# A change to a kernel

A Trainium2 kernel in raw Bass. Each change is traced through the code before it is run; then its result is given, and at the end why.

## The inputs

From the reference program:

~~~python
kernel_name = 'mk_macaron_d1_jaxref_r8_7745a9'
~~~

The reference program's inputs, by name, type and shape:

~~~text
L0_attn_x: float32 [8, 1024, 128]
L0_attn_Wq: float32 [128, 128]
L0_attn_bq: float32 [128]
L0_attn_Wk: float32 [128, 128]
L0_attn_bk: float32 [128]
L0_attn_Wv: float32 [128, 128]
L0_attn_bv: float32 [128]
L0_attn_Wo: float32 [128, 128]
L0_attn_bo: float32 [128]
L0_ffn_wqkv: float32 [2, 128, 1536]
L0_ffn_q_scale: float32 [2, 64]
L0_ffn_k_scale: float32 [2, 64]
L0_ffn_wo: float32 [2, 512, 128]
L0_ffn_ln_g: float32 [2, 128]
L0_ffn_ln_b: float32 [2, 128]
L0_ffn_w1: float32 [2, 128, 682]
L0_ffn_b1: float32 [2, 682]
L0_ffn_w2: float32 [2, 341, 128]
L0_ffn_b2: float32 [2, 128]
~~~

## The kernel

This version passes the check below. Parts that the changes do not touch are left out, as marked.

~~~python
from contextlib import ExitStack
import numpy as np
import concourse.bass as bass
from concourse import mybir
F32 = mybir.dt.float32
BF16 = mybir.dt.bfloat16
ACT = mybir.ActivationFunctionType
ALU = mybir.AluOpType
AX_X = mybir.AxisListType.X
P = 128
HEADS, DH, WIN = 8, 64, 64
INNER = HEADS * DH
HALF = P // 2
DEPTH = 2
HID = int(P * 4 * 2 / 3)
HID_CHUNKS = [(c, min(P, HID - c)) for c in range(0, HID, P)]
GROUP = 4
GCOLS = GROUP * P
QK_SCALE = 8.0
MASKED = -1e30
HD1 = DH + 1
BANK = 512
KT = WIN + P
def rotary_tables(n):
    half = np.arange(0, DH, 2, dtype=np.float32)
# ... lines 26 to 31 left out
    cos, sin = np.cos(freqs), np.sin(freqs)
# ... lines 33 to 46 left out
def macaron(nc, x_in, wq_in, bq_in, wk_in, bk_in, wv_in, bv_in, wo_in, bo_in,
            wqkv_in, qs_in, ks_in, fwo_in, lng_in, lnb_in, w1_in, b1_in, w2_in, b2_in,
            rot_in, mask_in, id_in, out):
    B, N, D = x_in.shape
    MT = N // P
# ... lines 52 to 55 left out
    with ExitStack() as whole:
        def keep(name, shape, dt=F32):
            return whole.enter_context(nc.sbuf_tensor(name, shape, dt))
        X = keep("X", [P, NT, D])
        Y = keep("Y", [P, NT, D])
        ident = keep("ident", [P, P])
        neg_half = keep("neg_half", [P, 16])
        ones_row = keep("ones_row", [1, P])
        psum = whole.enter_context(nc.psum_tensor("psum", [P, 8 * BANK], F32))
# ... lines 65 to 69 left out
        def bank(i, lo=0, hi=BANK, rows=slice(0, P)):
            return psum[rows, i * BANK + lo:i * BANK + hi]
# ... lines 72 to 82 left out
def wait(engine, semaphore, value):
    if value is not None and not (isinstance(value, int) and value <= 0):
        engine.wait_ge(semaphore, value)
def load_and_constants(nc, sems, X, ident, neg_half, ones_row, x_rows, id_in, B, MT):
    with ExitStack() as ctx:
# ... lines 88 to 91 left out
        def _(sp):
            for b in range(B):
                sp.dma_start(X[:, b * MT:(b + 1) * MT, :], x_rows[b]).then_inc(loaded, 16)
            sp.dma_start(ident[:], id_in).then_inc(loaded, 16)
            sp.wait_ge(loaded, 16 * (B + 1))
        @block.vector
        def _(dve):
            nc.vector.memset(neg_half[:], -0.5).then_inc(consts, 1)
            nc.vector.memset(ones_row[:], 1.0).then_inc(consts, 1)
            dve.wait_ge(consts, 2)
def layer_norm(nc, sems, name, src, dst, neg_half, B, MT):
    with ExitStack() as ctx:
# ... lines 104 to 118 left out
        def _(dve):
# ... lines 120 to 129 left out
            def normalise(b):
                dve.wait_ge(rstd_done, b + 1)
                for m in range(MT):
                    nc.vector.tensor_scalar(dst[:, b * MT + m, :], src[:, b * MT + m, :],
                                            mean_var[:, b % 2, m, 0:1], rstd[:, b % 2, m:m + 1],
                                            ALU.subtract, ALU.mult).then_inc(normed, 1)
# ... lines 136 to 141 left out
def add_half(nc, sems, name, X, Y, B, MT, out_rows):
    with ExitStack() as ctx:
# ... lines 144 to 147 left out
        def _(dve):
            for b in range(B):
                xs, ys = (t[:, b * MT:(b + 1) * MT, :].rearrange("p m d -> p (m d)") for t in (X, Y))
                nc.vector.scalar_tensor_tensor(out=xs, in0=ys, scalar=0.5, in1=xs, op0=ALU.mult,
                                               op1=ALU.add).then_inc(added, 1)
# ... lines 153 to 160 left out
def feed_forward(nc, sems, call, Y, ident, neg_half, ones_row, psum, bank, B, MT,
# ... lines 162 to 166 left out
    with ExitStack() as ctx:
        sb = lambda n, s, dt=F32: ctx.enter_context(nc.sbuf_tensor(f"{name}{call}_{n}", s, dt))
        sem = lambda n: sems(f"{name}_{n}")
        wqkv = sb("wqkv", [P, 3 * INNER])
        wo = sb("wo", [P, INNER // P, P])
        w1 = sb("w1", [P, 2 * HID])
        w1g = sb("w1g", [P, 2 * HID])
        w2 = sb("w2", [P, len(HID_CHUNKS), P])
        b1 = sb("b1", [P, 2, len(HID_CHUNKS)])
        b1g = sb("b1g", [P, 2, len(HID_CHUNKS)])
        b2 = sb("b2", [1, P])
# ... lines 178 to 181 left out
        cos = sb("cos", [P, MT, 2, DH])
        sin = sb("sin", [P, MT, 2, DH])
        mask32 = sb("mask32", [P, 2, BANK])
        mask = sb("mask", [P, 2, BANK], BF16)
        zero_row = sb("zero_row", [1, HALF])
        ident16 = sb("ident16", [P, P], BF16)
        ystage = sb("ystage", [P, 4, P])
        hT = sb("hT", [P, MT * P + 1])
        sq = sb("sq", [P, 2 * INNER])
# ... lines 191 to 193 left out
        qkn = sb("qkn", [P, 2 * INNER])
        qk_cos = sb("qk_cos", [P, 2 * INNER])
        qk_sin = sb("qk_sin", [P, 2 * INNER])
        qkr = sb("qkr", [P, 2 * INNER])
        qT = sb("qT", [P, 2, 4, P])
        kT = sb("kT", [P, 2, 4, KT])
        v = sb("v", [P, 4, HEADS, HD1])
        vprev = sb("vprev", [P, 4, HEADS, HD1])
        neg_max = sb("neg_max", [P, HEADS])
        shifted = sb("shifted", [P, HEADS * P])
        probs = sb("probs", [P, HEADS * P])
        probsT = sb("probsT", [P, HEADS * P])
        rsum = sb("rsum", [P, HEADS])
        o = sb("o", [P, INNER])
        oT = sb("oT", [P, INNER])
        x1 = sb("x1", [P, MT, 3, HALF])
        stats = sb("stats", [P, GROUP, 6])
        half_even, mean, half_diff, half_diff_sq, spread, spread_eps = (
            sb(n, [P, GROUP]) for n in ("half_even", "mean", "half_diff", "half_diff_sq", "spread", "spread_eps"))
        var_eps = sb("var_eps", [P, GROUP])
        rstd = sb("rstd", [P, GROUP])
        z = sb("z", [P, GROUP, P])
        zT = sb("zT", [P, GCOLS])
# ... lines 217 to 229 stand in the diff
         var_ready eps_ready rstd_ready z_ready zT_psum zT_ready ag_psum gate_ready hid_ready
         mlp_ready y_ready""".split())
        W_DMAS = 9 + 4 * 0 + 2 * len(HID_CHUNKS)
        staged = [sem(f"staged{i}") for i in range(4)]
        vprev_ready = [sem(f"vprev_ready{i}") for i in range(4)]
        layer_over = sem("layer_over")
        x1_shifted = [sem(f"x1_shifted{i}") for i in range(2)]
        heads = lambda t: t.rearrange("p (h d) -> p h d", d=DH)
        FIRST, LAST = -3, NT + 3
        def layers(engine, start, slot, over=None):
            with engine.Fori(DEPTH * call, DEPTH * call + DEPTH) as l:
                start(l)
                def at(s, b, j):
                    def tile(d):
                        if b is None:
                            n = s + d
                            if not 0 <= n < NT:
                                return None
                            return Tile(n, l * NT + n, l * (NT // GROUP) + n // GROUP, l * B + n // MT, n % MT)
                        n = j + d
                        return Tile(b * MT + n, l * NT + b * MT + n,
                                    l * (NT // GROUP) + b * (MT // GROUP) + n // GROUP,
                                    l * B + b + n // MT, n % MT)
                    return tile
                for s in range(FIRST, MT):
                    slot(s % GROUP, at(s, None, None))
                with engine.Fori(1, B - 1) as b:
                    for j in range(MT):
                        slot(j % GROUP, at(None, b, j))
                for s in range(NT - MT, LAST):
                    slot(s % GROUP, at(s, None, None))
                engine.wait_ge(y_ready, (l + 1) * (NT // GROUP))
                if over is not None:
                    engine.sem_inc(over, 1)
        def before(t, k, times=1):
            local = t.row + 1 - k if isinstance(t.row, int) else 1
            return None if local <= 0 else times * (t.n + 1 - k)
        def group_before(t, k, times=1):
            local = t.row // GROUP + 1 - k if isinstance(t.row, int) else 1
            return None if local <= 0 else times * (t.g + 1 - k)
        block = ctx.enter_context(nc.Block())
        @block.sync
        def _(sp):
            sp.dma_start(rot[:], rot_in.rearrange("t (m p) d -> p t m d", p=P)).then_inc(consts_in, 16)
            sp.dma_start(mask32[:], mask_in.rearrange("t p c -> p t c")).then_inc(consts_in, 16)
            def start(l):
# ... lines 276 to 278 left out
                sp.dma_start(wqkv[:], wqkv_in[bass.ds(l - DEPTH * call, 1)].rearrange("o d n -> d (o n)")).then_inc(w_in, 16)
                sp.dma_start(wo[:], wo_in[bass.ds(l - DEPTH * call, 1)].rearrange("o (c p) n -> p (o c) n", p=P)).then_inc(w_in, 16)
# ... lines 281 to 288 left out
                sp.dma_start(b2[:], row(b2_in)).then_inc(w_in, 16)
                sp.dma_start(lng[:], row(lng_in).rearrange("o p -> p o")).then_inc(w_in, 16)
                sp.dma_start(lnb[:], row(lnb_in).rearrange("o p -> p o")).then_inc(w_in, 16)
            def slot(phase, tile):
                if t := tile(3):
                    row = t.row if isinstance(t.row, int) else sp.snap(t.row)
                    wait(sp, staged_T, before(t, 4))
                    sp.dma_start(ystage[:, t.m % 4, :], Y[:, bass.ds(row, 1), :]
                                 .rearrange("p o d -> p (o d)")).then_inc(staged[t.m % 4], 16)
                if t := tile(-1):
                    wait(sp, x1_ready, before(t, 0))
                    sp.dma_start(x1[1:P, t.m, 1, :], x1[0:P - 1, t.m, 2, :]).then_inc(x1_shifted[t.m // GROUP], 16)
                    if t.m:
                        sp.dma_start(x1[0:1, t.m, 1, :], x1[P - 1:P, t.m - 1, 2, :]).then_inc(x1_shifted[t.m // GROUP], 16)
                    else:
                        sp.dma_start(x1[0:1, 0, 1, :], zero_row[:]).then_inc(x1_shifted[t.m // GROUP], 16)
                if t := tile(2):
                    wait(sp, v_ready, before(t, 0))
                    sp.dma_start(vprev[WIN:P, t.m % 4], v[0:WIN, t.m % 4]).then_inc(vprev_ready[t.m % 4], 16)
                    lo = v[WIN:P, (t.m - 1) % 4] if t.m else v[0:WIN, 0]
                    sp.dma_start(vprev[0:WIN, t.m % 4], lo).then_inc(vprev_ready[t.m % 4], 16)
# ... lines 310 to 312 left out
        def _(pool):
            def slot(phase, tile):
                if phase == 1 and (t := tile(-5)):
                    pool.wait_ge(eps_ready, t.g + 1)
                    nc.gpsimd.tensor_tensor(rstd[:], var_eps[:], neg_half[:, 0:GROUP], ALU.pow).then_inc(rstd_ready, 1)
                if t := tile(2):
                    wait(pool, floor_ready, before(t, 0))
                    wait(pool, qkn_ready, before(t, 1))
                    nc.gpsimd.tensor_tensor(rnorm[:], ssq_floor[:], neg_half[:], ALU.pow).then_inc(rnorm_ready, 1)
                    wait(pool, qkn_ready, before(t, 0))
                    wait(pool, qkr_ready, before(t, 1))
                    x = qkn[:].rearrange("p (t h e d) -> p t h e d", t=2, h=HEADS, e=2)
                    y = qk_sin[:].rearrange("p (t h e d) -> p t h e d", t=2, h=HEADS, e=2)
                    s = sin[:, t.m].rearrange("p t (e d) -> p t e d", e=2)
                    for e in range(2):
                        nc.gpsimd.tensor_tensor(
                            y[:, :, :, e, :], x[:, :, :, 1 - e, :],
                            s[:, :, e, :].unsqueeze(2).to_broadcast([P, 2, HEADS, DH // 2]),
                            ALU.mult).then_inc(sin_ready, 1)
            def start(l):
                pool.wait_ge(tables_ready, 4 * l + 4)
            layers(pool, start, slot)
        @block.scalar
        def _(act):
            def start(l):
                act.wait_ge(b1_ready, 2 * l + 2)
            def slot(phase, tile):
                if phase == 2 and (t := tile(-6)):
                    act.wait_ge(zT_psum, t.g + 1)
                    wait(act, ag_psum, group_before(t, 1, 3))
# ... lines 343 to 358 stand in the diff
                        act.wait_ge(shifted_ready, 2 * t.n + i + 1)
# ... lines 360 to 378 stand in the diff
                    nc.scalar.copy(qT[:, t.m % 2].rearrange("p c n -> p (c n)"), bank(5)).then_inc(qkT_ready, 1)
# ... lines 380 to 391 stand in the diff
            nc.vector.memset(v[:, :, :, DH:HD1], 1.0).then_inc(consts_done, 1)
            nc.vector.memset(hT[HALF:P, 0:1], 0.0).then_inc(consts_done, 1)
            nc.vector.memset(zero_row[:], 0.0).then_inc(consts_done, 1)
            nc.vector.tensor_copy(ident16[:], ident[:]).then_inc(consts_done, 1)
            dve.wait_ge(consts_in, 32 * call + 32)
            nc.vector.tensor_copy(mask[:], mask32[:]).then_inc(consts_done, 1)
            def start(l):
                dve.wait_ge(scales_in, 32 * (l + 1))
                for t in range(2):
                    nc.vector.tensor_tensor(cos[:, :, t, :], rot[:, t], qks[:, t:t + 1, :].to_broadcast([P, MT, DH]),
                                            ALU.mult).then_inc(tables_ready, 1)
                for e in range(2):
                    for t in range(2):
                        lo, other = e * (DH // 2), (1 - e) * (DH // 2)
                        ins = nc.vector.tensor_tensor(
                            sin[:, :, t, lo:lo + DH // 2], rot[:, 2 + t, :, lo:lo + DH // 2],
                            qks[:, t:t + 1, other:other + DH // 2].to_broadcast([P, MT, DH // 2]), ALU.mult)
                        if e == 1:
                            ins.then_inc(tables_ready, 1)
                dve.wait_ge(w_in, 16 * 15 * (l + 1))
                nc.vector.tensor_scalar(w1g[:], w1[:], lng[:, 0:1], None, ALU.mult).then_inc(w1g_ready, 1)
                dve.wait_ge(b1_psum, l + 1)
                pb = bank(7, 0, 6).rearrange("p (h c) -> p h c", h=2)
                nc.vector.tensor_tensor(b1g[:, :, 0:2], b1[:, :, 0:2], pb[:, :, 0:2], ALU.add).then_inc(b1_ready, 1)
                last = HID_CHUNKS[-1][1]
# ... lines 417 to 422 stand in the diff
                    h = lambda k: x1[:, m0 + k, 0:2, :].rearrange("p a d -> p (a d)")
                    for k in range(GROUP):
                        nc.vector.bn_stats(stats[:, k, :], h(k)).then_inc(stats_ready, 1)
                    dve.wait_ge(stats_ready, GROUP * (t.g + 1))
                    me, se, mo, so = (stats[:, :, i] for i in (1, 2, 4, 5))
                    nc.vector.tensor_scalar(half_even[:], me, 0.5, None, ALU.mult).then_inc(var_ready, 1)
                    nc.vector.tensor_tensor(spread[:], se, so, ALU.add).then_inc(var_ready, 1)
                    dve.wait_ge(var_ready, 6 * t.g + 2)
                    nc.vector.scalar_tensor_tensor(out=mean[:], in0=mo, scalar=0.5, in1=half_even[:],
                                                   op0=ALU.mult, op1=ALU.add).then_inc(var_ready, 1)
                    nc.vector.scalar_tensor_tensor(out=half_diff[:], in0=mo, scalar=-0.5, in1=half_even[:],
                                                   op0=ALU.mult, op1=ALU.add).then_inc(var_ready, 1)
                    nc.vector.tensor_scalar(spread_eps[:], spread[:], 1.0 / P, 1e-5, ALU.mult, ALU.add).then_inc(var_ready, 1)
                    dve.wait_ge(var_ready, 6 * t.g + 5)
                    nc.vector.tensor_tensor(half_diff_sq[:], half_diff[:], half_diff[:], ALU.mult).then_inc(var_ready, 1)
                    dve.wait_ge(var_ready, 6 * t.g + 6)
                    nc.vector.tensor_tensor(var_eps[:], half_diff_sq[:], spread_eps[:], ALU.add).then_inc(eps_ready, 1)
                    wait(dve, zT_psum, group_before(t, 1))
                    dve.wait_ge(rstd_ready, t.g + 1)
                    for k in range(GROUP):
                        nc.vector.tensor_scalar(z[:, k, :], h(k), mean[:, k:k + 1], rstd[:, k:k + 1],
                                                ALU.subtract, ALU.mult).then_inc(z_ready, 1)
                if phase == 2 and (t := tile(-6)):
                    for c, (lo, size) in enumerate(HID_CHUNKS):
# ... lines 447 to 474 stand in the diff
                        dve.wait_ge(y_ready, t.g - 1)
                    nc.vector.tensor_tensor(
# ... lines 477 to 487 stand in the diff
                                            ALU.add).then_inc(ssq_ready, 1)
                    wait(dve, ssq_ready, before(t, 0))
                    wait(dve, rnorm_ready, before(t, 1))
                    nc.vector.tensor_scalar_max(ssq_floor[:], ssq[:], 1e-24).then_inc(floor_ready, 1)
                if t := tile(0):
                    wait(dve, pv_ready, before(t, 0))
                    wait(dve, o_ready, before(t, 1, 2))
                    for i, bk in enumerate((7, 2)):
                        pv = bank(bk, 0, 4 * HD1).rearrange("p (h d) -> p h d", d=HD1)
                        nc.vector.reciprocal(rsum[:, 4 * i:4 * i + 4], pv[:, :, DH]).then_inc(rsum_ready, 1)
                    dve.wait_ge(rsum_ready, 2 * t.n + 2)
                    wait(dve, oT_psum, before(t, 1))
                    for i, bk in enumerate((7, 2)):
                        pv = bank(bk, 0, 4 * HD1).rearrange("p (h d) -> p h d", d=HD1)
                        nc.vector.tensor_tensor(
                            heads(o[:])[:, 4 * i:4 * i + 4, :], pv[:, :, 0:DH],
                            rsum[:, 4 * i:4 * i + 4].unsqueeze(2).to_broadcast([P, 4, DH]),
                            ALU.mult).then_inc(o_ready, 1)
                if t := tile(2):
                    wait(dve, rnorm_ready, before(t, 0))
                    wait(dve, sin_ready, before(t, 1, 2))
                    wait(dve, cos_ready, before(t, 1))
# ... lines 510 to 522 stand in the diff
            def start(l):
                pe.wait_ge(w_in, 16 * 15 * (l + 1))
                for half in range(2):
                    for c, (lo, size) in enumerate(HID_CHUNKS):
                        col = half * 3 + c
                        last = nc.tensor.matmul(bank(7, col, col + 1, slice(0, size)),
                                                w1[:, half * HID + lo:half * HID + lo + size], lnb[:, 0:1],
                                                start=True, stop=True)
                last.then_inc(b1_psum, 1)
# ... lines 532 to 641 stand in the diff
    N = MT * P
    with ExitStack() as ctx:
        sb = lambda n, s, dt=F32: ctx.enter_context(nc.sbuf_tensor(f"att_{n}", s, dt))
        sem = lambda n: sems(f"att_{n}")
        ys_in = [sem(f"ys_in{i}") for i in range(2)]
        w = sb("w", [P, 4, P])
        bias = sb("bias", [P, 3])
        bo = sb("bo", [1, P])
        bo_all = sb("bo_all", [P, P])
        ys = sb("ys", [P, 2, MT, P])
        xT = sb("xT", [P, N])
        qkvT = sb("qkvT", [P, 3, N])
        vo = sb("vo", [P, MT, P + 1])
        th_half = sb("th_half", [P, 2, N])
        th_full = sb("th_full", [P, 2, N])
        mix = sb("mix", [P, N])
# ... lines 658 to 660 left out
        probs = sb("probs", [P, 2, N])
        probsT = sb("probsT", [P, 2, N])
        rsum = sb("rsum", [P, 2])
        o = sb("o", [P, 2, P])
        (w_in, bo_psum, bo_ready, xT_psum, xT_ready, proj_psum, proj_ready, vo_psum, vo_ready,
         ones_done, scores_ready, half_ready, full_ready, mix_ready, theta_ready, top_ready, bias_ready,
         probs_ready, pT_psum, pT_ready, out_psum, rsum_ready, o_ready, obo_ready, x_ready) = map(
            sem, """w_in bo_psum bo_ready xT_psum xT_ready proj_psum proj_ready vo_psum vo_ready
            ones_done scores_ready half_ready full_ready mix_ready theta_ready top_ready bias_ready
            probs_ready pT_psum pT_ready out_psum rsum_ready o_ready obo_ready x_ready""".split())
# ... lines 671 to 676 left out
        def _(sp):
# ... lines 678 to 684 left out
            with sp.Fori(0, B // 2 - 1) as b2:
                for b in range(2):
                    row = sp.snap((b2 * 2 + b + 2) * MT)
                    wait(sp, xT_psum, 4 * b2 + 2 * b + 2)
                    sp.dma_start(ys[:, b], Y[:, bass.ds(row, MT), :]).then_inc(ys_in[b], 16)
        @block.tensor
        def _(pe):
            wait(pe, w_in, 16 * 8)
            nc.tensor.matmul(bank(7, 0, P), ones_row[:], bo[:], start=True, stop=True).then_inc(bo_psum, 1)
            wait(pe, bo_ready, 1)
            wait(pe, ones_done, 1)
            for b2 in pairs(pe):
                for par in range(2):
                    n = b2 * 2 + par
                    wait(pe, ys_in[par], 16 * (b2 + 1))
                    for i in range(2):
                        wait(pe, x_ready, 8 * n)
                        for m in range(4 * i, 4 * i + 4):
                            last = nc.tensor.transpose(bank(i, (m % 4) * P, (m % 4 + 1) * P), ys[:, par, m, :], ident[:])
                        last.then_inc(xT_psum, 1)
                    wait(pe, xT_ready, 2 * n + 2)
                    for i in range(3):
                        for half in range(2):
                            bk = (2 * i + half) % 6
                            last = nc.tensor.matmul(bank(bk), w[:, i, :], xT[:, half * BANK:(half + 1) * BANK],
                                                    start=True, stop=True)
                            last.then_inc(proj_psum, 1)
                    wait(pe, proj_ready, 6 * n + 6)
                    for i in range(2):
                        for m in range(4 * i, 4 * i + 4):
                            last = nc.tensor.matmul(bank(4 + i, (m % 4) * P, (m % 4 + 1) * P),
                                                    qkvT[:, 2, m * P:(m + 1) * P], w[:, 3, :], start=True, stop=True)
                        last.then_inc(vo_psum, 1)
                    wait(pe, vo_ready, 2 * n + 2)
                    def scores(m):
                        k = n * MT + m
                        wait(pe, theta_ready, k - 1)
                        wait(pe, full_ready, k - 1)
                        for half in range(2):
                            last = nc.tensor.matmul(bank(2 * (m % 2) + half), qkvT[:, 0, m * P:(m + 1) * P],
                                                    qkvT[:, 1, half * BANK:(half + 1) * BANK], start=True, stop=True)
                        last.then_inc(scores_ready, 1)
                    def weigh(m):
                        k = n * MT + m
                        wait(pe, probs_ready, k + 1)
                        for i in range(2):
                            wait(pe, pT_ready, 2 * k)
                            for c in range(4 * i, 4 * i + 4):
                                last = nc.tensor.transpose(bank(4 + i, (c % 4) * P, (c % 4 + 1) * P),
                                                           probs[:, m % 2, c * P:(c + 1) * P], ident[:])
                            last.then_inc(pT_psum, 1)
                    def product(m):
                        k = n * MT + m
                        wait(pe, pT_ready, 2 * k + 2)
                        wait(pe, o_ready, k - 1)
                        for c in range(MT):
                            last = nc.tensor.matmul(bank(6 + m % 2, 0, P + 1), probsT[:, m % 2, c * P:(c + 1) * P],
                                                    vo[:, c, :], start=(c == 0), stop=(c == MT - 1))
                        last.then_inc(out_psum, 1)
# ... lines 744 to 753 left out
        def _(act):
            for b2 in pairs(act):
                for par in range(2):
                    n = b2 * 2 + par
                    for i in range(2):
                        wait(act, xT_psum, 2 * n + i + 1)
                        wait(act, proj_psum, 6 * n)
                        nc.scalar.copy(xT[:, i * BANK:(i + 1) * BANK], bank(i)).then_inc(xT_ready, 1)
                    for m in range(MT + 1):
                        if m < MT:
                            k = n * MT + m
                            s = wide(bank, 2 * (m % 2))
                            wait(act, scores_ready, k + 1)
# ... lines 767 to 769 left out
                        if m >= 1:
# ... lines 771 to 774 left out
                            nc.scalar.activation(probs[:, q, :], theta[:, q, :], ACT.Exp, bias=bias_top[:, q:q + 1],
                                                 scale=0.1).then_inc(probs_ready, 1)
# ... lines 777 to 855 left out
~~~

## The check

Each version is built for the chip and then run in the instruction-level simulator with its race detector on. The run must end, and the outputs must be finite and agree with the reference within bounds. A version can fail by a data race, a semaphore race, a deadlock, NaN or inf, wrong values, a read of memory that it has not written, or a refusal by the build. The simulator fills memory that was never written with NaN and refuses most reads of bytes that still belong to an earlier tile.

## Change 1, to the kernel above

~~~diff
--- before.py
+++ after.py
@@ -217,13 +217,13 @@
         gate = sb("gate", [P, 2, GCOLS])
         hid = sb("hid", [P, len(HID_CHUNKS), GCOLS])
         (consts_in, consts_done, w_in, scales_in, w_ready, b1_psum, tables_ready, w1g_ready, b1_ready,
-         staged_T, hT_ready, qkv_ready, sq_ready, v_ready, ssq_ready, floor_ready,
+         staged_T, hT_ready, qk_psum, qkv_ready, sq_ready, v_ready, ssq_ready, floor_ready,
          rnorm_ready, qkn_ready, cos_ready, sin_ready, qkr_ready, qkT_psum, qkT_ready,
          scores_ready, max_ready, shifted_ready, probs_ready, probsT_psum, probsT_ready,
          pv_ready, rsum_ready, o_ready, oT_psum, oT_ready, attn_ready, x1_ready,
          stats_ready, var_ready, eps_ready, rstd_ready, z_ready, zT_psum, zT_ready, ag_psum,
          gate_ready, hid_ready, mlp_ready, y_ready) = map(sem, """consts_in consts_done w_in scales_in
-         w_ready b1_psum tables_ready w1g_ready b1_ready staged_T hT_ready qkv_ready sq_ready
+         w_ready b1_psum tables_ready w1g_ready b1_ready staged_T hT_ready qk_psum qkv_ready sq_ready
          v_ready ssq_ready floor_ready rnorm_ready qkn_ready cos_ready sin_ready qkr_ready
          qkT_psum qkT_ready scores_ready max_ready shifted_ready probs_ready probsT_psum probsT_ready
          pv_ready rsum_ready o_ready oT_psum oT_ready attn_ready x1_ready stats_ready
@@ -343,16 +343,12 @@
                     nc.scalar.copy(zT[:], bank(5)).then_inc(zT_ready, 1)
                     for c, (lo, size) in enumerate(HID_CHUNKS):
                         act.wait_ge(ag_psum, 3 * t.g + c + 1)
-                        if c >= 2:
-                            act.wait_ge(hid_ready, 3 * t.g + c - 1)
-                        else:
-                            wait(act, hid_ready, group_before(t, 1, 3))
-                        nc.scalar.activation(gate[0:size, c % 2, :], bank(6 if c % 2 == 0 else 4, rows=slice(0, size)),
+                        wait(act, hid_ready, 3 * t.g + c - 1 if c >= 2 else group_before(t, 1, 3))
+                        nc.scalar.activation(gate[0:size, c % 2, :], bank(6, rows=slice(0, size)),
                                              ACT.Gelu, bias=b1g[0:size, 1, c:c + 1]).then_inc(gate_ready, 1)
                 if t := tile(-1):
-                    wait(act, oT_psum, before(t, 0))
-                    wait(act, attn_ready, before(t, 1))
-                    nc.scalar.copy(oT[:], bank(5)).then_inc(oT_ready, 1)
+                    if not (phase == 2 and tile(-6)):
+                        out_of_heads(t)
                 if t := tile(0):
                     for i in range(2):
                         cols = slice(i * BANK, (i + 1) * BANK)
@@ -360,19 +356,28 @@
                         wait(act, probsT_psum, before(t, 1, 2))
                         nc.scalar.activation(probs[:, cols], shifted[:, cols], ACT.Exp).then_inc(probs_ready, 1)
                 if t := tile(2):
-                    wait(act, qkv_ready, before(t, 0))
+                    wait(act, qk_psum, before(t, 0))
                     wait(act, ssq_ready, before(t, 1))
                     nc.scalar.activation(sq[:], psum[:, 0:2 * BANK], ACT.Square).then_inc(sq_ready, 1)
+                    wait(act, qkv_ready, before(t, 0))
                     wait(act, pv_ready, before(t, 4))
                     if u := tile(-1):
                         act.wait_ge(vprev_ready[u.m % 4], 32 * (u.g + 1))
                     nc.scalar.copy(v[:, t.m % 4, :, 0:DH], heads(bank(2))).then_inc(v_ready, 1)
+                if phase == 2 and tile(-6) and (t := tile(-1)):
+                    out_of_heads(t)
                 if t := tile(3):
                     wait(act, staged_T, before(t, 0))
                     wait(act, qkv_ready, before(t, MT - 1))
                     nc.scalar.copy(hT[0:HALF, t.m * P:(t.m + 1) * P], bank(7, 384, 512, slice(0, HALF))).then_inc(hT_ready, 1)
                     nc.scalar.copy(hT[HALF:P, t.m * P + 1:(t.m + 1) * P + 1],
                                    bank(7, 384, 512, slice(HALF, P))).then_inc(hT_ready, 1)
+                if t := tile(0):
+                    for i in range(2):
+                        cols = slice(i * BANK, (i + 1) * BANK)
+                        act.wait_ge(probsT_psum, 2 * t.n + i + 1)
+                        wait(act, pv_ready, before(t, 1))
+                        nc.scalar.copy(probsT[:, cols], bank(3 + i)).then_inc(probsT_ready, 1)
                 if t := tile(1):
                     wait(act, qkT_psum, before(t, 0))
                     wait(act, scores_ready, before(t, 1))
@@ -380,12 +385,10 @@
                     src = bank(6).rearrange("p (c n) -> p c n", n=P)
                     nc.scalar.copy(kT[:, t.m % 2, :, WIN:KT], src).then_inc(qkT_ready, 1)
                     nc.scalar.copy(kT[:, (t.m + 1) % 2, :, 0:WIN], src[:, :, WIN:P]).then_inc(qkT_ready, 1)
-                if t := tile(0):
-                    for i in range(2):
-                        cols = slice(i * BANK, (i + 1) * BANK)
-                        act.wait_ge(probsT_psum, 2 * t.n + i + 1)
-                        wait(act, pv_ready, before(t, 1))
-                        nc.scalar.copy(probsT[:, cols], bank(3 + i)).then_inc(probsT_ready, 1)
+            def out_of_heads(t):
+                wait(act, oT_psum, before(t, 0))
+                wait(act, attn_ready, before(t, 1))
+                nc.scalar.copy(oT[:], bank(5)).then_inc(oT_ready, 1)
             layers(act, start, slot)
         @block.vector
         def _(dve):
@@ -417,6 +420,20 @@
                 nc.vector.tensor_tensor(b1g[0:last, :, 2:3], b1[0:last, :, 2:3], pb[0:last, :, 2:3],
                                         ALU.add).then_inc(b1_ready, 1)
             def slot(phase, tile):
+                if t := tile(0):
+                    for i in range(2):
+                        cols = slice(i * BANK, (i + 1) * BANK)
+                        s = bank(3 + i).rearrange("p (h k) -> p h k", k=P)
+                        wait(dve, scores_ready, before(t, 0))
+                        wait(dve, shifted_ready, 2 * t.n + i if i else before(t, 1, 2))
+                        nc.vector.tensor_reduce(neg_max[:, 4 * i:4 * i + 4], s, AX_X, ALU.max,
+                                                negate=True).then_inc(max_ready, 1)
+                        dve.wait_ge(max_ready, 2 * t.n + i + 1)
+                        wait(dve, probs_ready, before(t, 1, 2))
+                        nc.vector.tensor_tensor(
+                            shifted[:, cols].rearrange("p (h k) -> p h k", k=P), s,
+                            neg_max[:, 4 * i:4 * i + 4].unsqueeze(2).to_broadcast([P, 4, P]),
+                            ALU.add).then_inc(shifted_ready, 1)
                 if phase == 1 and (t := tile(-5)):
                     m0 = t.m
                     dve.wait_ge(x1_shifted[t.m // GROUP], 32 * GROUP * (t.b + 1))
@@ -447,28 +464,28 @@
                         dve.wait_ge(gate_ready, 3 * t.g + c + 1)
                         wait(dve, mlp_ready, group_before(t, 1))
                         nc.vector.scalar_tensor_tensor(
-                            out=hid[0:size, c, :], in0=bank(5 if c % 2 == 0 else 3, rows=slice(0, size)),
+                            out=hid[0:size, c, :], in0=bank(5, rows=slice(0, size)),
                             scalar=b1g[0:size, 0, c:c + 1], in1=gate[0:size, c % 2, :],
                             op0=ALU.add, op1=ALU.mult).then_inc(hid_ready, 1)
+                if t := tile(1):
+                    wait(dve, qkn_ready, before(t, 0))
+                    wait(dve, qkr_ready, before(t, 1))
+                    nc.vector.tensor_tensor(
+                        qk_cos[:].rearrange("p (t h d) -> p t h d", t=2, d=DH),
+                        qkn[:].rearrange("p (t h d) -> p t h d", t=2, d=DH),
+                        cos[:, t.m].unsqueeze(2).to_broadcast([P, 2, HEADS, DH]),
+                        ALU.mult).then_inc(cos_ready, 1)
+                if t := tile(1):
+                    wait(dve, sin_ready, before(t, 0, 2))
+                    wait(dve, cos_ready, before(t, 0))
+                    wait(dve, qkT_psum, before(t, 1))
+                    nc.vector.tensor_tensor(qkr[:], qk_cos[:], qk_sin[:], ALU.add).then_inc(qkr_ready, 1)
+                if phase == 2 and (t := tile(-6)):
                     dve.wait_ge(mlp_ready, t.g + 1)
                     nc.vector.tensor_tensor(
                         Y[:, bass.ds(t.row, GROUP), :].rearrange("p m (a d) -> p m a d", a=2),
                         bank(5).rearrange("p (m a d) -> p m a d", m=GROUP, a=2),
                         x1[:, t.m:t.m + GROUP, 0:3:2, :], ALU.add).then_inc(y_ready, 1)
-                if t := tile(0):
-                    for i in range(2):
-                        cols = slice(i * BANK, (i + 1) * BANK)
-                        s = bank(3 + i).rearrange("p (h k) -> p h k", k=P)
-                        wait(dve, scores_ready, before(t, 0))
-                        wait(dve, shifted_ready, 2 * t.n + i if i else before(t, 1, 2))
-                        nc.vector.tensor_reduce(neg_max[:, 4 * i:4 * i + 4], s, AX_X, ALU.max,
-                                                negate=True).then_inc(max_ready, 1)
-                        dve.wait_ge(max_ready, 2 * t.n + i + 1)
-                        wait(dve, probs_ready, before(t, 1, 2))
-                        nc.vector.tensor_tensor(
-                            shifted[:, cols].rearrange("p (h k) -> p h k", k=P), s,
-                            neg_max[:, 4 * i:4 * i + 4].unsqueeze(2).to_broadcast([P, 4, P]),
-                            ALU.add).then_inc(shifted_ready, 1)
                 if t := tile(-1):
                     wait(dve, attn_ready, before(t, 0))
                     if not (isinstance(t.row, int) and t.row < MT):
@@ -477,11 +494,6 @@
                         x1[:, t.m, 0:3:2, :], bank(6, 0, P).rearrange("p (a d) -> p a d", a=2),
                         Y[:, bass.ds(t.row, 1), :].rearrange("p o (a d) -> p (o a) d", a=2),
                         ALU.add).then_inc(x1_ready, 1)
-                if t := tile(1):
-                    wait(dve, sin_ready, before(t, 0, 2))
-                    wait(dve, cos_ready, before(t, 0))
-                    wait(dve, qkT_psum, before(t, 1))
-                    nc.vector.tensor_tensor(qkr[:], qk_cos[:], qk_sin[:], ALU.add).then_inc(qkr_ready, 1)
                 if t := tile(2):
                     wait(dve, sq_ready, before(t, 0))
                     nc.vector.tensor_reduce(ssq[:], sq[:].rearrange("p (h d) -> p h d", d=DH), AX_X,
@@ -510,13 +522,6 @@
                     nc.vector.tensor_tensor(heads(qkn[:]), heads(psum[:, 0:2 * BANK]),
                                             rnorm[:].unsqueeze(2).to_broadcast([P, 16, DH]),
                                             ALU.mult).then_inc(qkn_ready, 1)
-                    wait(dve, qkn_ready, before(t, 0))
-                    wait(dve, qkr_ready, before(t, 1))
-                    nc.vector.tensor_tensor(
-                        qk_cos[:].rearrange("p (t h d) -> p t h d", t=2, d=DH),
-                        qkn[:].rearrange("p (t h d) -> p t h d", t=2, d=DH),
-                        cos[:, t.m].unsqueeze(2).to_broadcast([P, 2, HEADS, DH]),
-                        ALU.mult).then_inc(cos_ready, 1)
             layers(dve, start, slot)
         @block.tensor
         def _(pe):
@@ -532,110 +537,148 @@
                 pe.wait_ge(b1_ready, 2 * l + 2)
                 pe.wait_ge(w1g_ready, l + 1)
                 pe.wait_ge(consts_done, 5 * call + 5)
+            def mlp_transpose(t, tile):
+                pe.wait_ge(z_ready, GROUP * (t.g + 1))
+                if u := tile(0):
+                    wait(pe, qkT_ready, before(u, 0, 3))
+                if u := tile(-2):
+                    wait(pe, x1_ready, before(u, 0))
+                for k in range(GROUP):
+                    last = nc.tensor.transpose(bank(5, k * P, (k + 1) * P), z[:, k, :], ident[:])
+                last.then_inc(zT_psum, 1)
+            def mlp_first(t, c):
+                lo, size = HID_CHUNKS[c]
+                if c == 0:
+                    pe.wait_ge(zT_ready, t.g + 1)
+                else:
+                    pe.wait_ge(hid_ready, 3 * t.g + c)
+                for half in range(2):
+                    last = nc.tensor.matmul(bank(5 + half, rows=slice(0, size)),
+                                            w1g[:, half * HID + lo:half * HID + lo + size], zT[:],
+                                            start=True, stop=True)
+                last.then_inc(ag_psum, 1)
+            def mlp_second(t):
+                pe.wait_ge(hid_ready, 3 * t.g + 3)
+                for k in range(GROUP):
+                    o_ = bank(5, k * P, (k + 1) * P)
+                    nc.tensor.matmul(o_, ones_row[:], b2[:], start=True, stop=False)
+                    for c, (lo, size) in enumerate(HID_CHUNKS):
+                        last = nc.tensor.matmul(o_, hid[0:size, c, k * P:(k + 1) * P], w2[0:size, c, :],
+                                                start=False, stop=(c == len(HID_CHUNKS) - 1))
+                last.then_inc(mlp_ready, 1)
+            def scores(t):
+                wait(pe, qkT_ready, before(t, 0, 3))
+                wait(pe, probsT_ready, before(t, 1, 2))
+                for i in range(2):
+                    nc.tensor.matmul(bank(3 + i), ident16[:], mask[:, 1 if t.m else 0, :],
+                                     start=True, stop=False, skip_group_check=True)
+                lo = 0 if t.m else WIN
+                for hh in range(4):
+                    for i in range(2):
+                        rows = slice(DH * i, DH * i + DH)
+                        q = qT[rows, t.m % 2, hh, :]
+                        k = kT[rows, t.m % 2, hh, :]
+                        nc.tensor.matmul(bank(3 + i, hh * P + lo, (hh + 1) * P, slice(0, WIN)), q[:, 0:WIN],
+                                         k[:, lo:P], start=False, stop=True, skip_group_check=True)
+                        last = nc.tensor.matmul(bank(3 + i, hh * P, (hh + 1) * P, slice(WIN, P)), q[:, WIN:P],
+                                                k[:, WIN:KT], start=False, stop=True, skip_group_check=True)
+                last.then_inc(scores_ready, 1)
+            def heads_transpose(t):
+                wait(pe, o_ready, before(t, 0, 2))
+                for c in range(INNER // P):
+                    last = nc.tensor.transpose(bank(5, c * P, (c + 1) * P), o[:, c * P:(c + 1) * P], ident[:])
+                last.then_inc(oT_psum, 1)
+            def project_qk(t):
+                wait(pe, hT_ready, before(t, 0, 2))
+                wait(pe, qkn_ready, before(t, 1))
+                for i in range(2):
+                    last = nc.tensor.matmul(bank(i), hT[:, t.m * P:(t.m + 1) * P],
+                                            wqkv[:, i * INNER:(i + 1) * INNER], start=True, stop=True)
+                last.then_inc(qk_psum, 1)
+            def project_v(t, u):
+                wait(pe, v_ready, before(t, 1))
+                if u:
+                    wait(pe, o_ready, before(u, 0, 2))
+                nc.tensor.matmul(bank(2), hT[:, t.m * P:(t.m + 1) * P], wqkv[:, 2 * INNER:3 * INNER],
+                                 start=True, stop=True).then_inc(qkv_ready, 1)
+            def project_out(t):
+                wait(pe, oT_ready, before(t, 0))
+                for c in range(INNER // P):
+                    last = nc.tensor.matmul(bank(6, 0, P), oT[:, c * P:(c + 1) * P], wo[:, c, :],
+                                            start=(c == 0), stop=(c == INNER // P - 1))
+                last.then_inc(attn_ready, 1)
+            def tokens_transpose(t):
+                pe.wait_ge(staged[t.m % 4], 16 * (t.g + 1))
+                wait(pe, hT_ready, before(t, 1, 2))
+                nc.tensor.transpose(bank(7, 384, 512), ystage[:, t.m % 4, :], ident[:]).then_inc(staged_T, 1)
+            def weights_transpose(t):
+                for i in range(2):
+                    pe.wait_ge(probs_ready, 2 * t.n + i + 1)
+                    for c in range(4 * i, 4 * i + 4):
+                        last = nc.tensor.transpose(bank(3 + i, (c % 4) * P, (c % 4 + 1) * P),
+                                                   probs[:, c * P:(c + 1) * P], ident[:])
+                    last.then_inc(probsT_psum, 1)
+            def rotated_transpose(t, u):
+                wait(pe, qkr_ready, before(t, 0))
+                if u:
+                    wait(pe, x1_ready, before(u, 0))
+                else:
+                    wait(pe, qkT_ready, before(t, 1, 3))
+                for c in range(8):
+                    last = nc.tensor.transpose(bank(5 + c // 4, (c % 4) * P, (c % 4 + 1) * P),
+                                               qkr[:, c * P:(c + 1) * P], ident[:])
+                last.then_inc(qkT_psum, 1)
+            def weigh_values(t):
+                pe.wait_ge(vprev_ready[t.m % 4], 32 * (t.g + 1))
+                wait(pe, o_ready, before(t, 1, 2))
+                pe.wait_ge(probsT_ready, 2 * t.n + 2)
+                for h in range(HEADS):
+                    at_h = (h % 2) * BANK + (h // 2) * P
+                    col = (h % 4) * HD1
+                    lo = 0 if t.m else WIN
+                    bk = (7, 2)[h // 4]
+                    nc.tensor.matmul(bank(bk, col, col + HD1, slice(WIN, P)),
+                                     probsT[:, at_h + WIN:at_h + P], v[:, t.m % 4, h, :],
+                                     start=True, stop=True)
+                    last = nc.tensor.matmul(bank(bk, col, col + HD1, slice(0, WIN)),
+                                            probsT[lo:P, at_h:at_h + WIN], vprev[lo:P, t.m % 4, h, :],
+                                            start=True, stop=True)
+                last.then_inc(pv_ready, 1)
             def slot(phase, tile):
-                if phase == 2 and (t := tile(-6)):
-                    pe.wait_ge(z_ready, GROUP * (t.g + 1))
-                    if u := tile(0):
-                        wait(pe, qkT_ready, before(u, 0, 3))
-                    if u := tile(-2):
-                        wait(pe, x1_ready, before(u, 0))
-                    for k in range(GROUP):
-                        last = nc.tensor.transpose(bank(5, k * P, (k + 1) * P), z[:, k, :], ident[:])
-                    last.then_inc(zT_psum, 1)
-                    pe.wait_ge(zT_ready, t.g + 1)
-                    for c, (lo, size) in enumerate(HID_CHUNKS):
-                        if c == 2:
-                            pe.wait_ge(hid_ready, 3 * t.g + 1)
-                        for half, bk in enumerate((5, 6) if c % 2 == 0 else (3, 4)):
-                            last = nc.tensor.matmul(bank(bk, rows=slice(0, size)),
-                                                    w1g[:, half * HID + lo:half * HID + lo + size], zT[:],
-                                                    start=True, stop=True)
-                        last.then_inc(ag_psum, 1)
-                    pe.wait_ge(hid_ready, 3 * t.g + 3)
-                    for k in range(GROUP):
-                        o_ = bank(5, k * P, (k + 1) * P)
-                        nc.tensor.matmul(o_, ones_row[:], b2[:], start=True, stop=False)
-                        for c, (lo, size) in enumerate(HID_CHUNKS):
-                            last = nc.tensor.matmul(o_, hid[0:size, c, k * P:(k + 1) * P], w2[0:size, c, :],
-                                                    start=False, stop=(c == len(HID_CHUNKS) - 1))
-                    last.then_inc(mlp_ready, 1)
-                if t := tile(0):
-                    wait(pe, qkT_ready, before(t, 0, 3))
-                    wait(pe, probsT_ready, before(t, 1, 2))
-                    for i in range(2):
-                        nc.tensor.matmul(bank(3 + i), ident16[:], mask[:, 1 if t.m else 0, :],
-                                         start=True, stop=False, skip_group_check=True)
-                    lo = 0 if t.m else WIN
-                    for hh in range(4):
-                        for i in range(2):
-                            h = 2 * hh + i
-                            rows = slice(DH * (h % 2), DH * (h % 2) + DH)
-                            q = qT[rows, t.m % 2, h // 2, :]
-                            k = kT[rows, t.m % 2, h // 2, :]
-                            nc.tensor.matmul(bank(3 + i, hh * P + lo, (hh + 1) * P, slice(0, WIN)), q[:, 0:WIN],
-                                             k[:, lo:P], start=False, stop=True, skip_group_check=True)
-                            last = nc.tensor.matmul(bank(3 + i, hh * P, (hh + 1) * P, slice(WIN, P)), q[:, WIN:P],
-                                                    k[:, WIN:KT], start=False, stop=True, skip_group_check=True)
-                    last.then_inc(scores_ready, 1)
-                if t := tile(-1):
-                    if phase == 2 and (u := tile(-6)):
-                        pe.wait_ge(y_ready, u.g + 1)
-                    wait(pe, o_ready, before(t, 0, 2))
-                    for c in range(INNER // P):
-                        last = nc.tensor.transpose(bank(5, c * P, (c + 1) * P), o[:, c * P:(c + 1) * P], ident[:])
-                    last.then_inc(oT_psum, 1)
-                if t := tile(2):
-                    wait(pe, hT_ready, before(t, 0, 2))
-                    wait(pe, qkn_ready, before(t, 1))
-                    wait(pe, v_ready, before(t, 1))
-                    if (u := tile(-1)):
-                        wait(pe, o_ready, before(u, 0, 2))
-                    for i in range(3):
-                        last = nc.tensor.matmul(bank(i), hT[:, t.m * P:(t.m + 1) * P],
-                                                wqkv[:, i * INNER:(i + 1) * INNER], start=True, stop=True)
-                    last.then_inc(qkv_ready, 1)
-                if t := tile(-1):
-                    wait(pe, oT_ready, before(t, 0))
-                    for c in range(INNER // P):
-                        last = nc.tensor.matmul(bank(6, 0, P), oT[:, c * P:(c + 1) * P], wo[:, c, :],
-                                                start=(c == 0), stop=(c == INNER // P - 1))
-                    last.then_inc(attn_ready, 1)
-                if t := tile(3):
-                    pe.wait_ge(staged[t.m % 4], 16 * (t.g + 1))
-                    wait(pe, hT_ready, before(t, 1, 2))
-                    nc.tensor.transpose(bank(7, 384, 512), ystage[:, t.m % 4, :], ident[:]).then_inc(staged_T, 1)
-                if t := tile(1):
-                    wait(pe, qkr_ready, before(t, 0))
-                    if (u := tile(-1)):
-                        wait(pe, x1_ready, before(u, 0))
-                    else:
-                        wait(pe, qkT_ready, before(t, 1, 3))
-                    for c in range(8):
-                        last = nc.tensor.transpose(bank(5 + c // 4, (c % 4) * P, (c % 4 + 1) * P),
-                                                   qkr[:, c * P:(c + 1) * P], ident[:])
-                    last.then_inc(qkT_psum, 1)
-                if t := tile(0):
-                    for i in range(2):
-                        pe.wait_ge(probs_ready, 2 * t.n + i + 1)
-                        for c in range(4 * i, 4 * i + 4):
-                            last = nc.tensor.transpose(bank(3 + i, (c % 4) * P, (c % 4 + 1) * P),
-                                                       probs[:, c * P:(c + 1) * P], ident[:])
-                        last.then_inc(probsT_psum, 1)
-                    pe.wait_ge(vprev_ready[t.m % 4], 32 * (t.g + 1))
-                    wait(pe, o_ready, before(t, 1, 2))
-                    pe.wait_ge(probsT_ready, 2 * t.n + 2)
-                    for h in range(HEADS):
-                        at_h = (h % 2) * BANK + (h // 2) * P
-                        col = (h % 4) * HD1
-                        lo = 0 if t.m else WIN
-                        bk = (7, 2)[h // 4]
-                        nc.tensor.matmul(bank(bk, col, col + HD1, slice(WIN, P)),
-                                         probsT[:, at_h + WIN:at_h + P], v[:, t.m % 4, h, :],
-                                         start=True, stop=True)
-                        last = nc.tensor.matmul(bank(bk, col, col + HD1, slice(0, WIN)),
-                                                probsT[lo:P, at_h:at_h + WIN], vprev[lo:P, t.m % 4, h, :],
-                                                start=True, stop=True)
-                    last.then_inc(pv_ready, 1)
+                mlp = tile(-6) if phase == 2 else None
+                done, now, soon, next_, last_ = tile(-1), tile(0), tile(1), tile(2), tile(3)
+                if mlp:
+                    mlp_transpose(mlp, tile)
+                if now:
+                    scores(now)
+                if mlp:
+                    mlp_first(mlp, 0)
+                elif done:
+                    heads_transpose(done)
+                if next_:
+                    project_qk(next_)
+                if mlp:
+                    mlp_first(mlp, 1)
+                if next_:
+                    project_v(next_, done)
+                if last_:
+                    tokens_transpose(last_)
+                if mlp:
+                    mlp_first(mlp, 2)
+                    mlp_second(mlp)
+                    if done:
+                        pe.wait_ge(y_ready, mlp.g + 1)
+                        heads_transpose(done)
+                if done:
+                    project_out(done)
+                if now:
+                    weights_transpose(now)
+                if soon:
+                    rotated_transpose(soon, done)
+                if now:
+                    if next_:
+                        pe.wait_ge(v_ready, next_.n + 1)
+                    weigh_values(now)
             layers(pe, start, slot)
 def attention(nc, sems, X, Y, ident, ones_row, bank, B, MT, wq_in, bq_in, wk_in, bk_in, wv_in, bv_in,
               wo_in, bo_in):
~~~

### Trace

1. Hunks in order.
- Semaphores: adds `qk_psum`.
- ACT MLP: Gelu always reads bank 6; `out_of_heads` moves later in MLP slots.
- ACT tile(2): Square waits `qk_psum`, the `v` copy waits `qkv_ready`; the `probsT` copy moves ahead of the qT/kT copies.
- DVE: the softmax block (banks 3, 4) moves to the slot's top; `hid` always reads bank 5; `qk_cos` moves from tile(2) to tile(1) of the next slot; `qkr` comes before the `Y` add.
- PE: split into functions; all MLP chunks use banks 5, 6; `project_qk` and `project_v` separate; `weights_transpose` before `rotated_transpose`; new `v_ready` wait before `weigh_values`.

2. Notation: slot s, layer 0, tile(d).n = s+d; `before(t,k,times)` = times·(n+1−k). MLP slots have phase 2 and s−6 ≥ 0: s = 6, 10, …, with g = (s−6)/4. The Trainium skill, "PSUM — Partial Sum Buffer", states that matmuls start and complete in program order, and that two engines on one bank and quadrant collide even at different columns.

3. Deadlock in slot 6, g = 0? PE order and needs:
- `mlp_transpose`: `z_ready` 4 (DVE slot 5), `qkT_ready` 21 (ACT slot 5), `x1_ready` 5 (DVE slot 5).
- `scores(6)`; DVE's first block consumes it, after `probs_ready` 12 from slot 5.
- `mlp_first(0)`: `zT_ready` 1, ACT's first copy. Gelu 0 then `hid` 0.
- `project_qk(8)`: `qkn_ready` 8, `hT_ready` 18, both from slot 5.
- `mlp_first(1)`: `hid_ready` 1. `project_v`: `v_ready` 8 (slot 5), `o_ready` 12 (tile 5, slot 5).
- `tokens_transpose(9)`, `mlp_first(2)` at `hid_ready` 2, `mlp_second` at 3. ACT runs the three Gelus first, each waiting only on `ag_psum` and earlier `hid_ready`; Gelu 2 waits `hid_ready` 1.
- DVE after `hid`: `qk_cos(7)` needs `qkn_ready` 8, `qkr_ready` 7; `qkr(7)` needs `sin_ready` 16 (Pool slot 5), `qkT_psum` 7. Then the `Y` add at `mlp_ready` 1.
- `heads_transpose(5)` at `y_ready` 1. ACT meanwhile: Exp(6), Square(8), `v` copy(8) (`pv_ready` 5, `vprev_ready` for tile 5), then `out_of_heads(5)`. None of these needs a later PE step.
- `project_out(5)`, DVE `x1(5)`, `weights_transpose(6)` at `probs_ready` 13, 14, `rotated_transpose(7)` at `x1_ready` 6, `weigh_values(6)` at `v_ready` 9 and `probsT_ready` 14; DVE tile(0) follows.
- DVE `ssq(8)` waits `sq_ready` 9; Pool `rnorm(8)` follows; `qkn(8)` closes the slot.
Every wait points backwards, so no cycle forms. On PE, non-MLP slots are a subset with `heads_transpose` early.

4. Banks 5, 6 inside the MLP. Chunk c overwrites both after `hid_ready, 3 * t.g + c`; `hid` c−1 itself waited `gate_ready`, so both readers of chunk c−1 have finished. Chunk 0 waits `zT_ready`, which ends the bank 5 copy; bank 6's earlier readers, the kT copies and `x1`, are covered by the waits in `mlp_transpose`. Bank 5 afterwards: `y_ready`, then `oT_ready` in `project_out`. Bank 6 in `project_out` follows `hid_ready` 3. Each reuse has its wait.

5. Banks 5, 6 in non-MLP slots. `heads_transpose(s−1)` follows `scores(s)`, whose `qkT_ready` 3(s+1) covers slot s−1's copies. After an MLP slot the `Y` add finished before that slot's `heads_transpose`. `project_out(s−1)` against `x1(s−2)` reading bank 6: `rotated_transpose` in slot s−1 waited `x1_ready` s−1. In the tail without `soon`, `heads_transpose` waits `o_ready` from a DVE block that follows `x1` and `dve.wait_ge(rsum_ready, …)`; this arrangement is unchanged. At s = NT+2, `done` is None, and `mlp_transpose` waits `x1_ready` only if tile(−2) exists; tile NT does not. `x1(NT−1)` precedes `z_ready` through `x1_shifted`, so bank 6 is free.

6. Banks 3, 4. `scores(s)` waits `probsT_ready` 2s; `weights_transpose` waits `probs_ready`, which follows `shifted_ready`. The MLP no longer touches them, so the earlier `scores` is safe. ACT's `probsT` copy reads bank 3+i after `probsT_psum` 2n+i+1.

7. Banks 0, 1. `project_qk(t)` waits `qkn_ready` t.n; `qkn(t−1)` follows `rnorm`, `ssq` and `sq_ready`, so the Square read is done as well. `qkn(t)` is ordered after the matmuls through `qk_psum`. One increment per tile matches `before(t, 0)`.

8. Bank 2. `project_v(s+2)` waits `v_ready` s+2 and `o_ready` 2s. `weigh_values(s)` writes bank 2 after the new `pe.wait_ge(v_ready, next_.n + 1)`, exactly the ACT copy of this slot. For s = −2, −1, 0 there is no `done` and `v_ready` alone suffices; at the layer boundary the `y_ready` wait in `layers` covers `o`.

9. Bank 7. Can `tokens_transpose(s+3)` collide with DVE reading `pv(s−1)`? `project_v` before it waited `o_ready` 2s whenever `done` exists; `last_` implies `next_` except s = −3, where only `b1_ready` matters and is waited in `start`. Can `weigh_values(s)` collide with ACT's `hT` copy(s+3) out of bank 7? The copy precedes the `probsT` copies on ACT and PE waits `probsT_ready` 2s+2. The Trainium skill, "PSUM — Partial Sum Buffer", calls the ScalarE queue strict FIFO without promising completion order; the earlier code leaned on the same queue position with the qT/kT copies in between, now with none. DVE's `pv(s)` read follows `pv_ready`, hence the same chain. This is the thinnest ordering found.

10. `qk_cos`, `qkn`, `qkr`. `qk_cos(t)` waits `qkn_ready` t+1 and `qkr_ready` t. `qkn(s+2)` overwrites after `wait(dve, cos_ready, before(t, 1))` = s+2, which is `qk_cos(s+1)` earlier in this slot, and `sin_ready` 2(s+2). `qkr(t)` waits `cos_ready` t+1. Pool's `qkr_ready` wait is now met earlier. Counts stay one per tile. `cos` is rewritten in DVE `start`, after the layer's `y_ready` wait.

11. Moved softmax block: `neg_max` and `shifted` keep their waits. `sq`, `oT`, `hT`, `gate` keep theirs; `hT`'s overwrite waits `qkv_ready`, now raised by the last matmul that reads it. `scores` with h = 2hh+i gives h%2 = i, h//2 = hh, identical. The merged `wait` uses a possibly symbolic value ≥ 1, which `wait` passes to `wait_ge`. The semaphore allocator `sems` is left out; one name is added in both lists at the same position.

12. Accumulation: `mlp_second` runs each group to its end in bank 5 before the next `start`; `scores` is contiguous on PE. Operands are unchanged in engine and memory.

13. Weighing. No cycle, miscount or unguarded reuse appeared. The riskiest access is `weigh_values` writing bank 7 after ACT's `hT` copy, held by `pe.wait_ge(probsT_ready, 2 * t.n + 2)`; next is bank 2, closed by `pe.wait_ge(v_ready, next_.n + 1)`. A race report there remains possible, but the version is expected to pass.

Verdict before the run: it passes the check (chance of passing: 77 in 100).

### Result

The version passed the check.

## Why change 1 passed

A near version failed with a data race:

~~~text
PsumBankConflict: PSUM bank conflict (core 0): Activation READ(psum) and the earlier PE WRITE(psum) both use PSUM bank 7, partitions 0-31, and nothing orders them: the earlier instruction is PE instruction #69 and engine Activation is only synchronized with PE instructions through #61.
Prior Instruction I-3904 :  PE Matmult out=[dt.float32@psum_set+3779:[[4096, 64], [1, 65]]] in=[dt.float32@ffn0_vprev_set+133315:[[2080, 64], [1, 65]], dt.float32@ffn0_probsT_set+66176:[[1024, 64], [1, 64]]] start_tensor_calc=True stop_tensor_calc=True tile_size=(64, 64) tile_position=(64, 0) 
[cut]
~~~

From that version to this one:

~~~diff
--- before.py
+++ after.py
@@ -367,4 +367,10 @@
                 if phase == 2 and tile(-6) and (t := tile(-1)):
                     out_of_heads(t)
+                if t := tile(3):
+                    wait(act, staged_T, before(t, 0))
+                    wait(act, qkv_ready, before(t, MT - 1))
+                    nc.scalar.copy(hT[0:HALF, t.m * P:(t.m + 1) * P], bank(7, 384, 512, slice(0, HALF))).then_inc(hT_ready, 1)
+                    nc.scalar.copy(hT[HALF:P, t.m * P + 1:(t.m + 1) * P + 1],
+                                   bank(7, 384, 512, slice(HALF, P))).then_inc(hT_ready, 1)
                 if t := tile(0):
                     for i in range(2):
@@ -380,10 +386,4 @@
                     nc.scalar.copy(kT[:, t.m % 2, :, WIN:KT], src).then_inc(qkT_ready, 1)
                     nc.scalar.copy(kT[:, (t.m + 1) % 2, :, 0:WIN], src[:, :, WIN:P]).then_inc(qkT_ready, 1)
-                if t := tile(3):
-                    wait(act, staged_T, before(t, 0))
-                    wait(act, qkv_ready, before(t, MT - 1))
-                    nc.scalar.copy(hT[0:HALF, t.m * P:(t.m + 1) * P], bank(7, 384, 512, slice(0, HALF))).then_inc(hT_ready, 1)
-                    nc.scalar.copy(hT[HALF:P, t.m * P + 1:(t.m + 1) * P + 1],
-                                   bank(7, 384, 512, slice(HALF, P))).then_inc(hT_ready, 1)
             def out_of_heads(t):
                 wait(act, oT_psum, before(t, 0))
~~~

The weakest place is PSUM bank 7. PE's `weigh_values` writes the low columns (`bk = (7, 2)[h // 4]`), and ACT's two `hT` copies read `bank(7, 384, 512, …)`. The Trainium skill, "PSUM — Partial Sum Buffer", gives the rule: two engines on one bank and quadrant collide even at disjoint columns.

No semaphore is dedicated to this pair. In this version the `tile(3)` block stands before the `probsT` copies in ACT's slot, and `weigh_values` waits, before its first matmul, with `pe.wait_ge(probsT_ready, 2 * t.n + 2)`, a count that the second `probsT` copy raises. The `hT` copies are thus ahead of the increment that PE waits for.

The near version has the `tile(3)` block at the end of ACT's slot. `probsT_ready` then rises before the `hT` copies, and PE goes on into bank 7. The copies wait on `staged_T`, raised by `tokens_transpose`, earlier on PE than `weigh_values`. The message names a PE matmul on `vprev` and `probsT` with 65 columns, partitions 0-31, against an Activation read of bank 7, the first `hT` copy (the one ACT read of bank 7 in this slot on those partitions), synchronized only through #61 while the matmul is #69.

The kernel before the change was protected the same way: its `hT` copies also preceded the `probsT` copies. The simulator accepts this ordering; whether queue position on ScalarE also gives completion order on the chip is not run.

The trace in hindsight. Step 9 decided it: it found that only the position of the `hT` copies ahead of the `probsT` copies, with `probsT_ready` at 2s+2, keeps `weigh_values` out of bank 7. The near version's conflict confirms that this was the place at risk. The doubt left in steps 9 and 13, a possible race report there, is settled for the simulator only. Step 11 rested on the left-out allocator `sems`, and said so; the pass shows that the added `qk_psum` was accepted.

To carry over. When blocks are reordered in an engine's slot, list for each PSUM bank every engine that touches it, at any columns, and find the wait between each pair. A wait on a later instruction's semaphore covers an earlier read only while that read stays ahead of it in the queue.
